# Selective state-space scan gated and combined with a two-expert token mixture

A Trainium2 kernel in raw Bass, and a series of changes to it. Each change is traced through the code, then its result is given.

The kernel takes 2048 tokens in four chunks of 512 and walks each chunk through eight tiles of 128 channels, with four quads of state columns per tile. For each quad, scalar writes the decays into the PSUM tensor `sc`, gpsimd fills one of the four slots of `drive`, vector scans, vector and gpsimd multiply by `c_all`, and PE sums the result into `y_ps`. Between the quads, fifteen expert slots per chunk pass through `x_slot`, `xT_slot` and `y_slot`; those buffers and `res` later serve as `second`, which holds the second gathered expert rows and then, in every chunk but the last, the residual rows. The sync queue moves weights, broadcast rows, slot rows and outputs. Each engine runs its own program, and counting semaphores alone order one engine or transfer against another.

## The inputs

The reference program's inputs, by name, type and shape:

~~~text
L0_attn_hidden_states: float32 [2, 1024, 512]
L0_attn_W_in: float32 [2048, 512]
L0_attn_conv_w: float32 [1024, 4]
L0_attn_conv_b: float32 [1024]
L0_attn_W_x: float32 [64, 1024]
L0_attn_W_dt: float32 [1024, 32]
L0_attn_b_dt: float32 [1024]
L0_attn_A_log: float32 [1024, 16]
L0_attn_D: float32 [1024]
L0_attn_W_out: float32 [512, 1024]
L0_ffn_gate_w: float32 [512, 8]
L0_ffn_expert_w: float32 [8, 512, 512]
~~~

## The kernel

This version passes the check below. Parts that the changes do not touch are left out, as marked.

~~~python
from contextlib import ExitStack
import concourse.bass as bass
from concourse import mybir
F32 = mybir.dt.float32
I32 = mybir.dt.int32
ALU = mybir.AluOpType
ACT = mybir.ActivationFunctionType
AX_X = mybir.AxisListType.X
P = 128
BATCH, SEQ, H = 2, 1024, 512
D_IN, N, K, R, E = 1024, 16, 4, 32, 8
TOK = BATCH * SEQ
TC = 512
NCH = TOK // TC
PER_ROW = SEQ // TC
NT = D_IN // P
HK = H // P
TT = TC // P
NG = 4
NQ = N // NG
CH = P // NG
NR = P // CH
UNITS = NR * NQ
SSM = R + 2 * N
ONES_ROW = 64
RMS_EPS, LN_EPS = 1e-6, 1e-5
LNEXP, SILU = "natural_log_exp_and_others", "silu_and_others"
TILES = NCH * NT
QUADS = NQ * TILES
RING = 4
REP = 16 * NR
SLOTS = 2 * TC // P + E - 1
ROWS = SLOTS * P
POOL_QUADS = (0, 1, 2)
SLOT_STEPS = {2: (0, 1, 2), 3: (3, 4), 4: (5, 6), 5: (7, 8), 6: (9, 10, 11), 7: (12, 13, 14)}
LAST_SLOT_STEPS = {2: (0, 1, 2), 3: (3, 4, 5), 4: (6, 7, 8), 5: (9, 10, 11), 6: (12, 13, 14)}
EARLY_X = {3: 1, 4: 3, 5: 5, 6: 7}
LATE_X = {2: 0, 3: 2, 4: 4, 5: 6}
def slots_at(c, t):
    return (SLOT_STEPS if c < NCH - 1 else LAST_SLOT_STEPS).get(t, ())
def early_x(c, t):
    return EARLY_X.get(t) if c < NCH - 1 else None
def late_x(c, t):
    return LATE_X.get(t) if c < NCH - 1 else None
def pool_pairs(m):
    return len(POOL_QUADS) * (m // NQ) + sum(q in POOL_QUADS for q in range(m % NQ))
def dve_pairs(m):
    return m - pool_pairs(m)
def kept_states(m):
    c, rest = divmod(m, NQ * NT)
    kept = 2 * NQ * NT * ((c + 1) // 2)
    return kept + (2 * rest if c % PER_ROW < PER_ROW - 1 else 0)
def scan_moe(nc, x, wx_in, wg_in, wdt_in, wxp, wring, gate_w, means, a_log, conv_w, conv_b, d_skip,
             token_ids, route_consts, bc_dram, rep_rows, xn_rows, order, slot_rows, out):
    with ExitStack() as ctx:
        def sb(name, *shape, dtype=F32):
            return ctx.enter_context(nc.sbuf_tensor(name, [P, *shape], dtype))
        def ps(name, *shape):
            return ctx.enter_context(nc.psum_tensor(name, [P, *shape], F32))
        def sem(name):
            return ctx.enter_context(nc.semaphore(name))
        xnT = sb("xnT", HK, TOK)
        drive = sb("drive", RING, NR, TC)
        rep = sb("rep", 2, NR, 2, TC)
        w_ring = sb("w_ring", 2, HK, H)
        w_x = sb("w_x", HK, P)
        w_g = sb("w_g", HK, P)
        w_dt = sb("w_dt", NT, P)
        w_ssm = sb("w_ssm", NT, SSM)
        w_gate = sb("w_gate", HK, CH)
        mean_w = sb("mean_w", SSM)
        eps = sb("eps", 1)
        xy = sb("xy", 2, NT, TC)
        gate = sb("gate", TC)
        moe = sb("moe", TT, H)
        b_all, c_all = sb("b_all", NQ, TC), sb("c_all", NQ, TC)
        x_pad = sb("x_pad", TC + K - 1)
        halo = sb("halo", NT, K - 1)
        no_halo = sb("no_halo", K - 1)
        t_e, t_w, t_l = sb("t_e", TC), sb("t_w", TC), sb("t_l", TC)
        dtu = sb("dtu", 2, TC)
        dt, u = dtu[:, 0, :], dtu[:, 1, :]
        dt_in = sb("dt_in", TC)
        x_slot = sb("x_slot", H)
# ... lines 85 to 88 left out
        a_neg = sb("a_neg", NT * UNITS)
        cw, cb, dsk = sb("cw", NT * K), sb("cb", NT), sb("dsk", NT)
        ident = sb("ident", P)
        stack = sb("stack", CH)
        diag = sb("diag", P)
        tok_ids = sb("tok_ids", 16, dtype=I32)
        row1, row2 = sb("row1", 16, dtype=I32), sb("row2", 16, dtype=I32)
        p1, p2 = sb("p1", 16), sb("p2", 16)
        e_row = sb("e_row", NCH * SLOTS, dtype=I32)
        slot_tok = sb("slot_tok", NCH * SLOTS, dtype=I32)
        spare = [moe[:, i, :] for i in range(TT)]
        ident_i, stats, mv = spare[0][:, 0:P], spare[1][:, 0:96], spare[1][:, 96:128]
        stats, mv = stats.rearrange("p (k f) -> p k f", f=6), mv.rearrange("p (k f) -> p k f", f=2)
        nv, nl, nr, nt_, m1 = (spare[1][:, 128 + 16 * k:144 + 16 * k] for k in range(5))
        logit, rank, cmp_ = (spare[2][:, 128 * k:128 * (k + 1)].rearrange("p (t e) -> p t e", e=E) for k in range(3))
        first, both, pos = (spare[0][:, 128 * k:128 * (k + 1)].rearrange("p (t e) -> p t e", e=E) for k in (1, 2, 3))
        ahead, sel = (spare[1][:, 128 * k:128 * (k + 1)].rearrange("p (t e) -> p t e", e=E) for k in (2, 3))
        count, tiles, tile0, tile1 = (spare[2][:, 384 + 32 * k:416 + 32 * k].rearrange("p (c e) -> p c e", e=E)
                                      for k in range(4))
        consts = spare[3][:, 0:2 * P + SLOTS]
        before, ones, slot_no = consts[:, 0:P], consts[:, P:2 * P], consts[:, 2 * P:2 * P + SLOTS]
        r1, r2, e1, e2, e_no = (spare[3][:, lo:lo + n] for lo, n in ((288, 16), (304, 16), (320, 16), (336, 16), (352, 60)))
        logit_T, past = res, res[:, 0:NCH * SLOTS * E].rearrange("p (c j e) -> p c j e", j=SLOTS, e=E)
        x_in = rep[:, :, :, :, :].rearrange("p a r k t -> p (a r k) t")
        x_w = drive[:, 0:2, :, :].rearrange("p s r t -> p (s r) t")
        second = [x_slot[:, :], xT_slot[:, :, :].rearrange("p k m -> p (k m)"), y_slot[:, :], res[:, :]]
        sc = ps("sc_ps", NR, TC)
        y_ps, x_ps, dt_ps, f_ps = ps("y_ps", TC), ps("x_ps", TC), ps("dt_ps", TC), ps("f_ps", TC)
        def x_bank(j):
            return sc[:, 2, :] if j < NT and j % 2 else x_ps[:, :]
        def out_bank(c, i):
            if c < NCH - 1:
                return x_ps[:, :] if i % 2 == 0 else f_ps[:, :]
            return (x_ps[:, :], dt_ps[:, :], f_ps[:, :], sc[:, 0, :])[i]
        def gate_bank(c, t):
            return x_ps if t == NT - 1 and c < NCH - 1 else dt_ps
        def residual(c, i):
            return second[i] if c < NCH - 1 else b_all[:, i, :]
        s_const = sem("s_const")
        s_x = [sem(f"s_x{g}") for g in range(NCH)]
        s_xw = sem("s_xw")
        s_wx, s_wg = sem("s_wx"), sem("s_wg")
        s_wdt = sem("s_wdt")
        s_dtu = sem("s_dtu")
        s_wr = [sem(f"s_wr{s}") for s in range(2)]
        s_bc0 = sem("s_bc0")
        s_b = [sem(f"s_b{q}") for q in range(NQ)]
        s_c = [sem(f"s_c{q}") for q in range(NQ)]
        s_rep = [sem(f"s_rep{a}") for a in range(2)]
        s_wo = [sem("s_wo0"), sem("s_wo1")]
        s_res = [sem(f"s_res{i}") for i in range(TT)]
        s_out = sem("s_out")
        id_zero, id_ok = sem("id_zero"), sem("id_ok")
        stack_ok = sem("stack_ok")
        a_exp, a_ok = sem("a_exp"), sem("a_ok")
        dve_link, act_link = sem("dve_link"), sem("act_link")
        ln_v, ln_r = sem("ln_v"), sem("ln_r")
        xn_ok = sem("xn_ok")
        tr_mm, tr_ev = sem("tr_mm"), sem("tr_ev")
        lgT_mm, lgT_ok, lg_mm = sem("lgT_mm"), sem("lgT_ok"), sem("lg_mm")
        lg_d, lg_e = sem("lg_d"), sem("lg_e")
        pick_ok, pos_mm = sem("pick_ok"), sem("pos_mm")
        slot_ok, prob_ok = sem("slot_ok"), sem("prob_ok")
        tok_zero = sem("tok_zero")
        s_zero, s_xn = sem("s_zero"), sem("s_xn")
        s_scat, s_list = sem("s_scat"), sem("s_list")
        s_gx = sem("s_gx")
        xt_mm, xt_ev = sem("xt_mm"), sem("xt_ev")
        s_ys = sem("s_ys")
        s_pair = [sem(f"s_pair{i}") for i in range(TT)]
        scaled, comb_ok = sem("scaled"), sem("comb_ok")
        diag_ok, skip_mm = sem("diag_ok"), sem("skip_mm")
        x_mm, x_ev = sem("x_mm"), sem("x_ev")
        pad_ok, tap_ok, halo_ok = sem("pad_ok"), sem("tap_ok"), sem("halo_ok")
        conv_ok, x_ok = sem("conv_ok"), sem("x_ok")
        g_mm, g_ok = sem("g_mm"), sem("g_ok")
        ssm_mm, sq_ok, mean_mm = sem("ssm_mm"), sem("sq_ok"), sem("mean_mm")
        ssm_r, dtin_ok = sem("ssm_r"), sem("dtin_ok")
        dt_mm = sem("dt_mm")
        abs_ok, exp_ok, ln_ok = sem("abs_ok"), sem("exp_ok"), sem("ln_ok")
        sp_ok, dt_ok, dt_cp = sem("sp_ok"), sem("dt_ok"), sem("dt_cp")
        decay_ok, drive_ok, scan_ok = sem("decay_ok"), sem("drive_ok"), sem("scan_ok")
        state_ok = sem("state_ok")
        low_ok, high_ok, pool_ok = sem("low_ok"), sem("high_ok"), sem("pool_ok")
        sum_ok = sem("sum_ok")
        gated = sem("gated")
        f_mm, f_ev = sem("f_mm"), sem("f_ev")
        moe_ok = sem("moe_ok")
        o_mm, o_mul, o_add = sem("o_mm"), sem("o_mul"), sem("o_add")
        x_t = x.rearrange("(n p) h -> n p h", p=P)
        out_t = out.rearrange("(n p) h -> n p h", p=P)
        w_rows = wring.rearrange("e p k m -> (e p) k m")
        block = ctx.enter_context(nc.Block())
        def column(t, q, r):
            return t * UNITS + q * NR + r
        def high_done(eng, m):
            if m % NQ in POOL_QUADS:
                eng.wait_ge(pool_ok, pool_pairs(m + 1))
            else:
                eng.wait_ge(high_ok, dve_pairs(m + 1))
        def rep_landed(eng, k):
            eng.wait_ge(s_rep[k % 2], REP * (k // 2 + 1))
        @block.sync
        def _(sp):
            for i in range(TT):
                sp.dma_start(x_in[:, i, :], x_t[i]).then_inc(s_x[0], 16)
            sp.dma_start(x_w[:, :, :].rearrange("p t (k m) -> p t k m", k=HK),
                         wx_in.rearrange("t p k m -> p t k m")).then_inc(s_xw, 16)
# ... lines 197 to 201 left out
            for g in range(1, NCH):
                for i in range(TT):
                    sp.dma_start(x_in[:, g * TT + i, :], x_t[g * TT + i]).then_inc(s_x[g], 16)
            def load_w_g(n):
                if n:
                    sp.wait_ge(g_mm, n)
                sp.dma_start(w_g[:, :, :], wg_in[n % NT]).then_inc(s_wg, 16)
            def load_w_x(j):
                if j > NT:
                    sp.wait_ge(x_mm, j)
                sp.dma_start(w_x[:, :, :], wx_in[j % NT]).then_inc(s_wx, 16)
# ... lines 213 to 222 left out
            def load_order(c):
                sp.wait_ge(s_scat, 16 * 2 * TT * (c + 1))
                sp.dma_start(slot_tok[:, SLOTS * c:SLOTS * (c + 1)],
                             order[c].rearrange("(j p) o -> p (j o)", p=P),
                             allow_slow_non_contiguous=True).then_inc(s_list, 16)
            def load_expert(c, j):
                if j >= 2:
                    sp.wait_ge(f_mm, SLOTS * c + j - 1)
                row = sp.value_load(e_row[0:1, SLOTS * c + j:SLOTS * c + j + 1], min_val=0, max_val=P * (E - 1))
                sp.dma_start(w_ring[:, j % 2, :, :], w_rows[bass.ds(row, P), :, :]).then_inc(s_wr[j % 2], 16)
            def load_w_out(c):
                sp.wait_ge(f_mm, SLOTS * (c + 1))
                for slot, half in ((1, 0), (0, 1)):
                    sp.dma_start(w_ring[:, slot, :, :], wring[E + half]).then_inc(s_wr[slot], 16)
            def store_slot(c, j):
                m = SLOTS * c + j
                sp.wait_ge(f_ev, m + 1)
                sp.dma_start(slot_rows[c][P * j:P * (j + 1), :], y_slot[:, :]).then_inc(s_ys, 16)
            def keep_rows(k):
                sp.wait_ge(dt_ok, k + 1)
                sp.wait_ge(dt_cp, k + 1)
                if k >= 2:
                    rep_landed(sp, k - 2)
                sp.dma_start(rep_rows[k % 2], dtu[:, :, :].rearrange("p k t -> p (k t)")).then_inc(s_dtu, 16)
            def spread(k):
                sp.wait_ge(s_dtu, 16 * (k + 1))
                if k >= 2:
                    sp.wait_ge(decay_ok, UNITS * (k - 1))
                    sp.wait_ge(drive_ok, NQ * (k - 1))
                for r in range(NR):
                    rows = rep_rows[k % 2, CH * r:CH * (r + 1), :].rearrange("c (o f) -> c o f", o=1)
                    sp.dma_start(rep[:, k % 2, r, :, :].rearrange("p k t -> p (k t)"),
                                 rows.broadcast_to([CH, NG, 2 * TC])).then_inc(s_rep[k % 2], 16)
            def store_rows(c):
                sp.wait_ge(dtin_ok, c + 1)
                sp.dma_start(bc_dram[c], dt_in[R:R + 2 * N, :]).then_inc(s_bc0, 16)
            def spread_rows(c, q, k, dst, done):
                rows = bc_dram[c, k:k + N, :].rearrange("(o g q) t -> q o g t", o=1, q=NQ)[q]
                sp.dma_start(dst[:, q, :], rows.broadcast_to([CH, NG, TC])).then_inc(done[q], 16)
            def spread_b(c, q):
                if q == 0:
                    sp.wait_ge(s_bc0, 16 * (c + 1))
                if c:
                    sp.wait_ge(drive_ok, NQ * (NT * c - 1) + q + 1)
                spread_rows(c, q, 0, b_all, s_b)
            def spread_c(c, q):
                if c:
                    m = NQ * (NT * c - 1) + q
                    sp.wait_ge(low_ok, m + 1)
                    high_done(sp, m)
                spread_rows(c, q, N, c_all, s_c)
            def store(c, i):
                k = TT * c + i
                sp.wait_ge(o_add, k + 1)
                sp.dma_start(out_t[k], moe[:, i, :]).then_inc(s_out, 16)
            def load_residual(c, i):
                k = TT * c + i
                if c < NCH - 1:
                    sp.wait_ge(comb_ok, k + 1)
                sp.dma_start(residual(c, i), x_t[k]).then_inc(s_res[i], 16)
            store_rows(0)
            for q in range(NQ):
                spread_b(0, q)
            keep_rows(0)
            sp.wait_ge(s_xn, 16 * 16)
            sp.wait_ge(tr_mm, 16)
            spread(0)
            for q in range(NQ):
                spread_c(0, q)
            load_order(0)
            load_expert(0, 0)
            load_expert(0, 1)
            for n in range(TILES):
                c, t = divmod(n, NT)
                slots = slots_at(c, t)
                chunk_end = t == NT - 1 and c < NCH - 1
                if t and slots_at(c, t - 1):
                    j = slots_at(c, t - 1)[-1]
                    store_slot(c, j)
                    if j + 2 < SLOTS:
                        load_expert(c, j + 2)
                if c and t == 0:
                    store_slot(c - 1, SLOTS - 1)
                if chunk_end:
                    store_rows(c + 1)
                    for q in range(NQ):
                        spread_b(c + 1, q)
                    spread_c(c + 1, 0)
                if c and t == 0:
                    spread_c(c, 2)
                    spread_c(c, 3)
                    load_w_out(c - 1)
                    load_order(c)
                if n + 1 < TILES and not chunk_end:
                    keep_rows(n + 1)
                if early_x(c, t) is not None and early_x(c, t) < NT - 1:
                    load_w_x(NT * (c + 1) + early_x(c, t) + 1)
                if n + 1 < TILES:
                    load_w_g(n + 1)
                if n + 1 < TILES and not chunk_end:
                    spread(n + 1)
                if c and t == 1:
                    for i in range(TT):
                        load_residual(c - 1, i)
                if c and t == 2:
                    store(c - 1, 0)
                    store(c - 1, 1)
                    sp.wait_ge(o_mm, TT * c)
                    load_expert(c, 0)
                    load_expert(c, 1)
# ... lines 333 to 362 left out
        def _(pool):
            pool.memset(ident_i[:, :], 0.0).then_inc(id_zero, 1)
            pool.wait_ge(id_zero, 1)
            pool.affine_select(out=ident[:, :], in_=ident_i[:, :], compare_op=ALU.not_equal, fill=1.0, base=0,
                               pattern=[[-1, P]], channel_multiplier=1).then_inc(id_ok, 1)
            pool.memset(slot_tok[:, :], 0).then_inc(tok_zero, 1)
            def put_in_order(c, lo, hi):
                for k in range(TT * c + lo, TT * c + hi):
                    for row in (row1, row2):
                        pool.indirect_dma_start(order[c][:, :], bass.IndirectOffsetOnAxis(ap=row[:, k:k + 1], axis=0),
                                                tok_ids[:, k:k + 1], None).then_inc(s_scat, 16)
            def gather_slot(c, j):
                m = SLOTS * c + j
                if c and j == 0:
                    pool.wait_ge(o_add, TT * (c - 1) + 1)
                if m:
                    pool.wait_ge(xt_mm, m)
                if j == 0:
                    pool.wait_ge(s_list, 16 * (c + 1))
                pool.indirect_dma_start(x_slot[:, :], None, xn_rows[:, :],
                                        bass.IndirectOffsetOnAxis(ap=slot_tok[:, m:m + 1], axis=0)).then_inc(s_gx, 16)
            def gather_pairs(c, lo, hi):
                if lo == 0:
                    pool.wait_ge(s_ys, 16 * SLOTS * (c + 1))
                    if c:
                        pool.wait_ge(s_out, 16 * TT * c)
                for i in range(lo, hi):
                    k = TT * c + i
                    for dst, row in ((moe[:, i, :], row1), (second[i], row2)):
                        pool.indirect_dma_start(dst, None, slot_rows[c][:, :],
                                                bass.IndirectOffsetOnAxis(ap=row[:, k:k + 1], axis=0)).then_inc(s_pair[i], 16)
            def drives(m):
                n, q = divmod(m, NQ)
                if n >= TILES:
                    return
                c, t = divmod(n, NT)
                if m >= RING:
                    pool.wait_ge(sum_ok, m - RING + 1)
                if q == 0:
                    rep_landed(pool, n)
                if t == 0:
                    pool.wait_ge(s_b[q], 16 * (c + 1))
                pool.tensor_tensor(drive[:, m % RING, :, :], rep[:, n % 2, :, 1, :],
                                   b_all[:, q:q + 1, :].broadcast_to([P, NR, TC]), ALU.mult).then_inc(drive_ok, 1)
            def high_products(m):
                n, q = divmod(m, NQ)
                if q not in POOL_QUADS:
                    return
                c, t = divmod(n, NT)
                pool.wait_ge(scan_ok, NR * (m + 1))
                if c % PER_ROW < PER_ROW - 1:
                    pool.wait_ge(state_ok, kept_states(m) + 2)
                if t == 0:
                    pool.wait_ge(s_c[q], 16 * (c + 1))
                pool.tensor_tensor(drive[:, m % RING, 2:4, :], drive[:, m % RING, 2:4, :],
                                   c_all[:, q:q + 1, :].broadcast_to([P, 2, TC]), ALU.mult).then_inc(pool_ok, 1)
            def add_residual(c, i):
                k = TT * c + i
                pool.wait_ge(o_mul, k + 1)
                pool.wait_ge(s_res[i], 16 * (c + 1))
                pool.tensor_tensor(moe[:, i, :], moe[:, i, :], residual(c, i), ALU.add).then_inc(o_add, 1)
            pool.wait_ge(slot_ok, 1)
            pool.wait_ge(s_const, 16 * 9)
            pool.wait_ge(s_zero, 16 * NCH)
            put_in_order(0, 0, TT)
            pool.wait_ge(x_mm, NT)
            drives(0)
            drives(1)
            for n in range(TILES):
                c, t = divmod(n, NT)
                slots = slots_at(c, t)
                drives(NQ * n + 2)
                if c and t == 0:
                    gather_pairs(c - 1, 0, 2)
                if c < NCH - 1 and t == 1:
                    put_in_order(c + 1, 0, 2)
                high_products(NQ * n)
                drives(NQ * n + 3)
                if c and t == 0:
                    gather_pairs(c - 1, 2, TT)
                if c < NCH - 1 and t == 1:
                    put_in_order(c + 1, 2, TT)
                if len(slots) > 1:
                    gather_slot(c, slots[1])
                high_products(NQ * n + 1)
                drives(NQ * n + 4)
                if len(slots) > 2:
                    gather_slot(c, slots[2])
                if c and t == 1:
                    add_residual(c - 1, 0)
                if c and t == 2:
                    add_residual(c - 1, 3)
                high_products(NQ * n + 2)
                drives(NQ * n + 5)
                if c and t == 1:
                    add_residual(c - 1, 1)
                    add_residual(c - 1, 2)
                if t < NT - 1 and slots_at(c, t + 1):
                    gather_slot(c, slots_at(c, t + 1)[0])
                if c == NCH - 1 and t == NT - 2:
                    gather_pairs(c, 0, TT)
            for i in range(TT):
                add_residual(NCH - 1, i)
        @block.scalar
        def _(act):
            links = [0]
            act.preload_act_table_set(LNEXP)
            def link(ins):
                links[0] += 1
                ins.then_inc(act_link, 1)
                act.wait_ge(act_link, links[0])
            def copy_transposed(tiles):
                for k in tiles:
                    act.wait_ge(tr_mm, k + 1)
                    act.copy(xnT[:, :, P * k:P * (k + 1)],
                             sc[:, k % 2, :].rearrange("p (k t) -> p k t", k=HK)).then_inc(tr_ev, 1)
            def copy_x(j):
                c, t = divmod(j, NT)
                if j:
                    act.wait_ge(conv_ok, j)
                    act.wait_ge(halo_ok, j)
                pad = halo[:, t, :] if c % PER_ROW else no_halo[:, :]
                act.activation(x_pad[:, 0:K - 1], pad, ACT.Copy).then_inc(pad_ok, 1)
                act.wait_ge(x_mm, j + 1)
# ... lines 487 to 492 left out
            def silu_x(j):
                c, t = divmod(j, NT)
                act.wait_ge(conv_ok, j + 1)
                if c >= 2:
                    act.wait_ge(o_mm, TT * (c - 1))
                act.activation(xy[:, c % 2, t, :], x_bank(j), ACT.Silu).then_inc(x_ok, 1)
# ... lines 499 to 521 left out
            def softplus(k):
                act.wait_ge(dt_mm, k + 1)
                if k:
                    act.wait_ge(dt_ok, k)
                act.activation(t_e[:, :], dt_ps[:, :], ACT.Abs).then_inc(abs_ok, 1)
                act.wait_ge(abs_ok, k + 1)
                act.activation(t_e[:, :], t_e[:, :], ACT.Exp, scale=-1.0).then_inc(exp_ok, 1)
                act.wait_ge(exp_ok, k + 1)
                act.activation(t_w[:, :], t_e[:, :], ACT.Identity, bias=1.0)
                act.activation(t_l[:, :], t_e[:, :], ACT.Ln, bias=1.0).then_inc(ln_ok, 1)
            def keep_dt(k):
                act.wait_ge(dt_ok, k + 1)
                if k:
                    act.wait_ge(s_dtu, 16 * k)
                act.copy(dt, dt_ps[:, :]).then_inc(dt_cp, 1)
            def keep_states(m, h):
                n, q = divmod(m, NQ)
                c, t = divmod(n, NT)
                if c % PER_ROW == PER_ROW - 1:
                    return
                lo = column(t, q, 2 * h)
                if h and q in POOL_QUADS:
                    last = drive[:, m % RING, 2:4, TC - 1]
                else:
                    last = sc[:, 2 * h:2 * h + 2, TC - 1]
                act.activation(state[:, lo:lo + 2], last, ACT.Copy).then_inc(state_ok, 1)
            def decays(m, h):
                n, q = divmod(m, NQ)
                if n >= TILES:
                    return
                t = n % NT
                if m:
                    if h == 0:
                        act.wait_ge(low_ok, m)
                    elif (m - 1) % NQ in POOL_QUADS:
                        act.wait_ge(scan_ok, NR * m)
                    else:
                        act.wait_ge(high_ok, dve_pairs(m))
                    keep_states(m - 1, h)
                    if (m - 1) // (NQ * NT) % PER_ROW < PER_ROW - 1:
                        act.wait_ge(state_ok, kept_states(m - 1) + h + 1)
                if q == 0 and h == 0:
                    rep_landed(act, n)
                for r in (2 * h, 2 * h + 1):
                    lo = column(t, q, r)
                    act.activation(sc[:, r, :], rep[:, n % 2, r, 0, :], ACT.Exp,
                                   scale=a_neg[:, lo:lo + 1]).then_inc(decay_ok, 1)
            def copy_slot_T(c, j):
                m = SLOTS * c + j
                act.wait_ge(xt_mm, m + 1)
                if m:
                    act.wait_ge(f_mm, m)
                act.copy(xT_slot[:, :, :], f_ps[:, :].rearrange("p (k t) -> p k t", k=HK)).then_inc(xt_ev, 1)
            def copy_slot_y(c, j):
                m = SLOTS * c + j
                act.wait_ge(f_mm, m + 1)
                if m:
                    act.wait_ge(s_ys, 16 * m)
                act.copy(y_slot[:, :], f_ps[:, :]).then_inc(f_ev, 1)
            def diagonal(n):
                if n:
                    act.wait_ge(skip_mm, n)
                act.activation(diag[:, :], ident[:, :], ACT.Copy, scale=dsk[:, n % NT:n % NT + 1]).then_inc(diag_ok, 1)
            def silu_gate(n):
                c, t = divmod(n, NT)
                act.wait_ge(g_mm, n + 1)
                if n:
                    act.wait_ge(gated, n)
                act.activation(gate[:, :], gate_bank(c, t)[:, :], ACT.Silu).then_inc(g_ok, 1)
            def scale_first(c):
                if c == 0:
                    act.wait_ge(prob_ok, 1)
                for i in range(TT):
                    act.wait_ge(s_pair[i], 16 * 2 * (c + 1))
                    act.activation(moe[:, i, :], moe[:, i, :], ACT.Copy,
                                   scale=p1[:, TT * c + i:TT * c + i + 1]).then_inc(scaled, 1)
            def silu_moe(c, lo, hi):
                act.wait_ge(comb_ok, TT * c + hi)
                act.activation(moe[:, lo:hi, :], moe[:, lo:hi, :], ACT.Silu).then_inc(moe_ok, hi - lo)
            def rms(c):
                act.wait_ge(ssm_mm, c + 1)
                if c:
                    act.wait_ge(dt_ok, NT * c)
                act.activation(t_e[0:SSM, :], dt_ps[0:SSM, :], ACT.Square).then_inc(sq_ok, 1)
            def rms_root(c):
                act.wait_ge(mean_mm, c + 1)
                link(act.activation(t_w[0:SSM, :], x_ps[0:SSM, :], ACT.Ln, bias=eps[0:SSM, 0:1]))
                act.activation(t_w[0:SSM, :], t_w[0:SSM, :], ACT.Exp, scale=-0.5).then_inc(ssm_r, 1)
            rms(0)
            rms_root(0)
            softplus(0)
            keep_dt(0)
            softplus(1)
            act.wait_ge(a_ok, 1)
            decays(0, 0)
            for n in range(TILES):
                c, t = divmod(n, NT)
                m = NQ * n
                slots = slots_at(c, t)
                early, late = early_x(c, t), late_x(c, t)
                chunk_end = t == NT - 1 and c < NCH - 1
                rms_tile = t == NT - 2 and c < NCH - 1
                decays(m, 1)
                if chunk_end:
                    softplus(n + 1)
                elif t < NT - 1:
                    keep_dt(n + 1)
                if t and len(slots_at(c, t - 1)) > 1:
                    copy_slot_y(c, slots_at(c, t - 1)[-1])
# ... lines 631 to 682 left out
        def _(dve):
            links = [0]
            def link(ins):
                links[0] += 1
                ins.then_inc(dve_link, 1)
                dve.wait_ge(dve_link, links[0])
            def newton(v, r, t):
                link(dve.tensor_tensor(t, v, r, ALU.mult))
                link(dve.tensor_tensor(t, t, r, ALU.mult))
                link(dve.tensor_scalar(t, t, -0.5, 1.5, ALU.mult, ALU.add))
                link(dve.tensor_tensor(r, r, t, ALU.mult))
# ... lines 694 to 710 left out
            def normalise(count, lo, hi):
                dve.wait_ge(ln_r, count)
                newton(nv[:, lo:hi], nr[:, lo:hi], nt_[:, lo:hi])
                for k in range(lo, hi):
                    dve.tensor_scalar(x_in[:, k, :], x_in[:, k, :], mv[:, k, 0:1], nr[:, k:k + 1],
                                      ALU.subtract, ALU.mult).then_inc(xn_ok, 1)
# ... lines 717 to 787 left out
            def route_weights():
                dve.wait_ge(lg_e, 1)
                for pick, e_sum in ((first, e1), (both, e2)):
                    link(dve.tensor_tensor(sel[:, :, :], pick[:, :, :], logit[:, :, :], ALU.mult))
                    link(dve.tensor_reduce(e_sum, sel[:, :, :], AX_X, ALU.add))
                link(dve.tensor_tensor(r1, e1, e2, ALU.add))
                link(dve.reciprocal(r1, r1))
                link(dve.tensor_tensor(p1[:, :], e1, r1, ALU.mult))
                dve.tensor_tensor(p2[:, :], e2, r1, ALU.mult).then_inc(prob_ok, 1)
            def convolve(j):
                t = j % NT
                dve.wait_ge(tap_ok, j + 1)
                for k in range(1, K):
# ... lines 801 to 803 left out
                    if k < K - 1:
                        link(tap)
                    else:
                        tap.then_inc(conv_ok, 1)
            dve.wait_ge(dve_link, links[0])
# ... lines 809 to 829 left out
            def scans(m, h):
# ... lines 831 to 837 left out
                for r in (2 * h, 2 * h + 1):
                    lo = column(t, q, r)
                    to = drive[:, m % RING, r, :] if h and q in POOL_QUADS else sc[:, r, :]
                    dve.wait_ge(decay_ok, NR * m + r + 1)
                    dve.tensor_tensor_scan(to, sc[:, r, :], drive[:, m % RING, r, :],
                                           state[:, lo:lo + 1] if follows else 0.0,
                                           ALU.mult, ALU.add).then_inc(scan_ok, 1)
            def products(m, h):
                n, q = divmod(m, NQ)
                c, t = divmod(n, NT)
                dve.wait_ge(scan_ok, NR * m + 2 * h + 2)
                if t == 0 and h == 0:
                    dve.wait_ge(s_c[q], 16 * (c + 1))
                dve.tensor_tensor(drive[:, m % RING, 2 * h:2 * h + 2, :], sc[:, 2 * h:2 * h + 2, :],
                                  c_all[:, q:q + 1, :].broadcast_to([P, 2, TC]),
                                  ALU.mult).then_inc(high_ok if h else low_ok, 1)
            def high(m):
                if m % NQ not in POOL_QUADS:
                    products(m, 1)
            def gate_tile(n):
                c, t = divmod(n, NT)
                dve.wait_ge(sum_ok, NQ * (n + 1))
                dve.wait_ge(g_ok, n + 1)
                dve.tensor_tensor(xy[:, c % 2, t, :], y_ps[:, :], gate[:, :], ALU.mult).then_inc(gated, 1)
            def combine(c):
                for i in range(TT):
                    k = TT * c + i
                    dve.wait_ge(scaled, k + 1)
                    dve.scalar_tensor_tensor(out=moe[:, i, :], in0=second[i], scalar=p2[:, k:k + 1], in1=moe[:, i, :],
                                             op0=ALU.mult, op1=ALU.add).then_inc(comb_ok, 1)
            def out_tile(c, i):
                k = TT * c + i
                dve.wait_ge(o_mm, k + 1)
                dve.wait_ge(moe_ok, k + 1)
                dve.tensor_tensor(moe[:, i, :], out_bank(c, i), moe[:, i, :], ALU.mult).then_inc(o_mul, 1)
# ... lines 873 to 937 left out
        def _(pe):
            pe.wait_ge(id_ok, 1)
            def transposes(tiles):
                for k in tiles:
                    pe.wait_ge(xn_ok, k + 1)
                    if k >= 2:
                        pe.wait_ge(tr_ev, k - 1)
                    for h in range(HK):
                        last = pe.transpose(sc[:, k % 2, P * h:P * (h + 1)], x_in[:, k, P * h:P * (h + 1)],
                                            ident[:, :])
                    last.then_inc(tr_mm, 1)
            def router_logits():
                for h in range(HK):
                    for c in range(NCH):
                        last = pe.matmul(f_ps[CH * c:CH * (c + 1), :], w_gate[:, h, :],
                                         xnT[:, h, TC * c:TC * (c + 1)], start=(h == 0), stop=(h == HK - 1))
                last.then_inc(lgT_mm, 1)
            def turn_logits():
                pe.wait_ge(lgT_ok, 1)
                for j in range(TT):
                    last = pe.transpose(sc[:, 3, P * j:P * (j + 1)], logit_T[:, P * j:P * (j + 1)], ident[:, :])
                last.then_inc(lg_mm, 1)
            def count_pairs():
                pe.wait_ge(pick_ok, 1)
                for k, m in enumerate((before, ones)):
                    last = pe.matmul(y_ps[:, P * k:P * (k + 1)], m, both[:, :, :].rearrange("p t e -> p (t e)"),
                                     start=True, stop=True)
                last.then_inc(pos_mm, 1)
            def project_x(j, w):
                c, t = divmod(j, NT)
                for h in range(HK):
                    last = pe.matmul(x_bank(j), w(h), xnT[:, h, TC * c:TC * (c + 1)],
                                     start=(h == 0), stop=(h == HK - 1))
                last.then_inc(x_mm, 1)
            def next_x(j):
                c, t = divmod(j, NT)
                pe.wait_ge(s_wx, 16 * (j - NT + 1))
                pe.wait_ge(x_ok, j)
                if t == 0:
                    pe.wait_ge(dtin_ok, c)
                    if c >= 2:
                        pe.wait_ge(o_mul, TT * (c - 1))
                project_x(j, lambda h: w_x[:, h, :])
            def add_ssm(c, t):
                pe.wait_ge(x_ok, NT * c + t + 1)
                mm = pe.matmul(dt_ps[0:SSM, :], w_ssm[:, t, :], xy[:, c % 2, t, :], start=(t == 0), stop=(t == NT - 1))
                if t == NT - 1:
                    mm.then_inc(ssm_mm, 1)
            def means_of(c):
                pe.wait_ge(sq_ok, c + 1)
                pe.wait_ge(x_ok, NT * (c + 1))
                pe.matmul(x_ps[0:SSM, :], mean_w[0:SSM, :], t_e[0:SSM, :], start=True, stop=True).then_inc(mean_mm, 1)
# ... lines 990 to 1000 left out
            def gate_in(n):
# ... lines 1002 to 1005 left out
                if gate_bank(c, t) is x_ps:
                    pe.wait_ge(dtin_ok, c + 2)
                else:
                    pe.wait_ge(dt_ok, min(n + 2, TILES))
                    pe.wait_ge(dt_cp, min(n + 2, TILES))
# ... lines 1011 to 1014 left out
            def turn_slot(c, j):
                m = SLOTS * c + j
                pe.wait_ge(s_gx, 16 * (m + 1))
                if m:
                    pe.wait_ge(f_ev, m)
                if c and j == 0:
                    pe.wait_ge(o_mul, TT * c)
                for h in range(HK):
                    last = pe.transpose(f_ps[:, P * h:P * (h + 1)], x_slot[:, P * h:P * (h + 1)], ident[:, :])
                last.then_inc(xt_mm, 1)
            def expert(c, j):
                m = SLOTS * c + j
                loads = (9 if j % 2 == 0 else 8) * c + j // 2 + 1
                pe.wait_ge(s_wr[j % 2], 16 * loads)
                pe.wait_ge(xt_ev, m + 1)
                for h in range(HK):
                    last = pe.matmul(f_ps[:, :], xT_slot[:, h, :], w_ring[:, j % 2, h, :],
                                     start=(h == 0), stop=(h == HK - 1))
                last.then_inc(f_mm, 1)
            def skip(n):
                c, t = divmod(n, NT)
                pe.wait_ge(diag_ok, n + 1)
                if n:
                    pe.wait_ge(gated, n)
                pe.matmul(y_ps[:, :], diag[:, :], xy[:, c % 2, t, :], start=True, stop=False).then_inc(skip_mm, 1)
            def sums(m):
                pe.wait_ge(low_ok, m + 1)
                high_done(pe, m)
                for r in range(NR):
                    last = pe.matmul(y_ps[CH * r:CH * (r + 1), :], stack[:, :], drive[:, m % RING, r, :],
                                     start=False, stop=(m % NQ == NQ - 1))
                last.then_inc(sum_ok, 1)
            def out_tile(c, i, lo=0, hi=NT):
                k = TT * c + i
                pe.wait_ge(gated, NT * c + hi)
                if c < NCH - 1:
# ... lines 1051 to 1054 left out
                    elif i == 1:
                        pe.wait_ge(f_ev, SLOTS * (c + 1))
                    else:
                        pe.wait_ge(o_mul, k - 1)
                elif lo == 0:
# ... lines 1060 to 1065 left out
                    elif i == 2:
                        pe.wait_ge(f_ev, SLOTS * NCH)
                    else:
                        pe.wait_ge(low_ok, QUADS)
                for t in range(lo, hi):
                    w = xy[:, 1 - c % 2, t, :] if c == NCH - 1 else w_ring[:, 1 - t // HK, t % HK, :]
                    last = pe.matmul(out_bank(c, i), xy[:, c % 2, t, P * i:P * (i + 1)], w,
                                     start=(t == 0), stop=(t == NT - 1))
# ... lines 1074 to 1159 left out
def kernel(**inputs):
    import numpy as np
    import concourse.bacc as bacc
    from concourse.bass_utils import run_bass_kernel_spmd
    v = {k.split("_", 2)[2] if k.startswith("L0") else k: np.asarray(a) for k, a in inputs.items()}
    f = np.float32
    w_in = v["W_in"].reshape(2, NT, P, HK, P).transpose(0, 1, 4, 3, 2)
# ... lines 1167 to 1199 left out
    aps = [nc.dram_tensor(k, a.shape, I32 if a.dtype == np.int32 else F32, kind="ExternalInput").ap()
           for k, a in arrays.items()]
    bc = nc.dram_tensor("bc_rows", (NCH, 2 * N, TC), F32, kind="Internal").ap()
    rep_rows = nc.dram_tensor("rep_rows", (2, P, 2 * TC), F32, kind="Internal").ap()
    xn_rows = nc.dram_tensor("xn_rows", (TOK, H), F32, kind="Internal").ap()
    order = [nc.dram_tensor(f"order{c}", (ROWS, 1), I32, kind="Internal").ap() for c in range(NCH)]
    slot_rows = [nc.dram_tensor(f"slot_rows{c}", (ROWS, H), F32, kind="Internal").ap() for c in range(NCH)]
    out = nc.dram_tensor("out", (TOK, H), F32, kind="ExternalOutput").ap()
# ... lines 1208 to 1211 left out
~~~

## The check

Each version is built for the chip and then run in the instruction-level simulator with its race detector on. The run must end, and the outputs must be finite and agree with the reference within bounds. A version can fail by a data race (a PSUM bank conflict among them), a semaphore race, a deadlock, NaN or inf, wrong values, a read of memory that it has not written, or a refusal by the build. The simulator fills memory that was never written with NaN and refuses most reads of bytes that still belong to an earlier tile.

## Change 1, to the kernel above

~~~diff
--- before.py
+++ after.py
@@ -31,7 +31,7 @@
 REP = 16 * NR
 SLOTS = 2 * TC // P + E - 1
 ROWS = SLOTS * P
-POOL_QUADS = (0, 1, 2)
+POOL_QUADS = ()
 SLOT_STEPS = {2: (0, 1, 2), 3: (3, 4), 4: (5, 6), 5: (7, 8), 6: (9, 10, 11), 7: (12, 13, 14)}
 LAST_SLOT_STEPS = {2: (0, 1, 2), 3: (3, 4, 5), 4: (6, 7, 8), 5: (9, 10, 11), 6: (12, 13, 14)}
 EARLY_X = {3: 1, 4: 3, 5: 5, 6: 7}
~~~

The change empties `POOL_QUADS`, so the upper-half products of every quad now run on vector, as only those of quad 3 did. Two things are to be checked: whether `add_residual`'s reads of `xT_slot` and `y_slot` are ordered before `copy_slot_T` and `copy_slot_y` overwrite those buffers in the next chunk, and whether `scans`, `keep_states`, `decays` and `high_done` agree on where the upper states lie and on the `high_ok` counts.

`add_residual(c - 1, 1)` on gpsimd reads `second[1]`, which is `xT_slot`; scalar's `copy_slot_T(c, 0)` writes it. For c = 1 the copy waits for `xt_mm` at 16 and `f_mm` at 15. Behind `xt_mm`, `turn_slot` needs `s_gx`, and `gather_slot(1, 0)` asks for `o_add` at 1, which is add 0. That gather follows add 1 in program order, but the Trainium skill's GPSIMD page says consecutive Pool instructions are no barrier between the cores. `high_products`, whose `pool_ok` would follow the adds, now returns at `if q not in POOL_QUADS:`. The write can land while add 1 still reads.

`y_slot` has a similar gap: `load_expert(1, 0)` sits behind `store(0, 1)` and `o_add` at 2, leaving add 2 uncovered. `expert` waits for `xt_ev`, so `xT_slot` is overwritten first.

At the second place, `scans` and `keep_states` both pick `sc`, and `dve_pairs(m)` equals m, matching one `high_ok` per quad. That agrees; the race on `xT_slot` stands.

Verdict: it fails with a data race.

Result: the version failed with a data race.

~~~text
RaceCondition: Single-core race (core 0)
WRITE(xT_slot) without proper synchronization with prior op READ(xT_slot) which is Pool instruction #99, but this WRITE is only synchronized with Pool instructions through #98.
Prior Instruction I-2023 :  PL TensorTensor wait:S[s_res1]>=16 out=[dt.float32@moe_set+512:[[2048, 128], [1, 512]]] in=[dt.float32@moe_set+512:[[2048, 128], [1, 512]], dt.float32@xT_slot_set:[[512, 128], [1, 512]]] op=AluOpType.add  update:S[o_add]++1
Current Instruction I-3492 : ACT TensorCopy wait:S[f_mm]>=15 out=[dt.float32@xT_slot_set:[[512, 128], [1, 512]]] in=[dt.float32@f_ps_set:[[512, 128], [1, 512]]]  update:S[xt_ev]++1
~~~

## Change 2, to the kernel above

~~~diff
--- before.py
+++ after.py
@@ -31,7 +31,7 @@
 REP = 16 * NR
 SLOTS = 2 * TC // P + E - 1
 ROWS = SLOTS * P
-POOL_QUADS = (0, 1, 2)
+POOL_QUADS = ()
 SLOT_STEPS = {2: (0, 1, 2), 3: (3, 4), 4: (5, 6), 5: (7, 8), 6: (9, 10, 11), 7: (12, 13, 14)}
 LAST_SLOT_STEPS = {2: (0, 1, 2), 3: (3, 4, 5), 4: (6, 7, 8), 5: (9, 10, 11), 6: (12, 13, 14)}
 EARLY_X = {3: 1, 4: 3, 5: 5, 6: 7}
@@ -571,12 +571,16 @@
                 act.wait_ge(xt_mm, m + 1)
                 if m:
                     act.wait_ge(f_mm, m)
+                if c and j == 0:
+                    act.wait_ge(o_add, TT * (c - 1) + 2)
                 act.copy(xT_slot[:, :, :], f_ps[:, :].rearrange("p (k t) -> p k t", k=HK)).then_inc(xt_ev, 1)
             def copy_slot_y(c, j):
                 m = SLOTS * c + j
                 act.wait_ge(f_mm, m + 1)
                 if m:
                     act.wait_ge(s_ys, 16 * m)
+                if c and j == 0:
+                    act.wait_ge(o_add, TT * (c - 1) + 3)
                 act.copy(y_slot[:, :], f_ps[:, :]).then_inc(f_ev, 1)
             def diagonal(n):
                 if n:
~~~

The change empties `POOL_QUADS`, moving all upper-half products to vector, and adds `o_add` waits to `copy_slot_T` and `copy_slot_y` for the first slot of each later chunk. Two things are to be checked: whether the two `o_add` counts cover the adds that read `xT_slot` and `y_slot`, and whether gpsimd can reach those adds without anything that scalar issues behind the new waits.

Gpsimd issues adds 0, 1 and 2 of chunk c - 1 in tile t = 1 and add 3 in t = 2, each raising `o_add` by one. For c = 1, `copy_slot_T(1, 0)` waits for 2 and `copy_slot_y(1, 0)` for 3. By the Trainium skill's GPSIMD and TensorE pages, each Q7 core is strict FIFO and an instruction completes when all eight are done, so 2 covers add 1 on `xT_slot` and 3 covers add 2 on `y_slot`. Later slots follow: `copy_slot_T` waits for the previous `f_mm`, and `copy_slot_y` for the previous store in `s_ys`.

The new wait in `copy_slot_T` stands behind `xt_mm` at 16. `turn_slot` raises that only after `s_gx`, and `gather_slot(1, 0)` is issued after `add_residual(c - 1, 2)`. Gpsimd has therefore passed every wait of adds 0 to 2. `copy_slot_y` stands behind `expert`, which needs `xt_ev` from that copy, so no circle forms.

With the tuple empty, `dve_pairs(m)` is m, and `high` raises `high_ok` once per quad.

Verdict: it passes the check.

Result: the version passed the check.

## Change 3, to the kernel above

~~~diff
--- before.py
+++ after.py
@@ -136,7 +136,7 @@
         s_c = [sem(f"s_c{q}") for q in range(NQ)]
         s_rep = [sem(f"s_rep{a}") for a in range(2)]
         s_wo = [sem("s_wo0"), sem("s_wo1")]
-        s_res = [sem(f"s_res{i}") for i in range(TT)]
+        s_res = sem("s_res")
         s_out = sem("s_out")
         id_zero, id_ok = sem("id_zero"), sem("id_ok")
         stack_ok = sem("stack_ok")
@@ -279,7 +279,7 @@
                 k = TT * c + i
                 if c < NCH - 1:
                     sp.wait_ge(comb_ok, k + 1)
-                sp.dma_start(residual(c, i), x_t[k]).then_inc(s_res[i], 16)
+                sp.dma_start(residual(c, i), x_t[k]).then_inc(s_res, 16)
             store_rows(0)
             for q in range(NQ):
                 spread_b(0, q)
@@ -419,7 +419,7 @@
             def add_residual(c, i):
                 k = TT * c + i
                 pool.wait_ge(o_mul, k + 1)
-                pool.wait_ge(s_res[i], 16 * (c + 1))
+                pool.wait_ge(s_res, 16 * (k + 1) if c < NCH - 1 else 16 * TT * NCH)
                 pool.tensor_tensor(moe[:, i, :], moe[:, i, :], residual(c, i), ALU.add).then_inc(o_add, 1)
             pool.wait_ge(slot_ok, 1)
             pool.wait_ge(s_const, 16 * 9)
~~~

The change replaces the four `s_res` semaphores with a single one, on which `add_residual` waits for a running count, or for the full total in the last chunk. Two things are to be checked: whether `s_res` at `16 * (k + 1)` shows that load `k` into `second[i]` has fully landed, and whether all last-chunk loads into `b_all` can be issued without waiting on an add that needs the total.

On sync, four `load_residual(c - 1, i)` calls follow one another at t = 1. Each waits only for `comb_ok` at k + 1 and adds 16 to `s_res`; none waits for the load before it. For chunk 0, four transfers can be in flight, lifting `s_res` from 0 to 64, while `add_residual(0, 0)` waits for 16. The Trainium skill's DMA page says that the 16 engines of a 128-partition transfer each post their own +1, and that two DMAs in flight on one semaphore let the later one fill the earlier one's count. Fifteen engines of load 0 plus one of load 1 already make 16. The add can then read `second[0]` with part of its rows still holding expert output. The count does not say which load landed, so this wait races.

In the last chunk `load_residual` skips its `comb_ok` wait and itself waits on no add. The total, `16 * TT * NCH`, is 256, exactly sixteen loads of 16, so it is met only when all have landed. The earlier chunks' running counts are what break.

Verdict: it fails with a semaphore race.

Result: the version failed with a semaphore race.

~~~text
SemaphoreRace: Pool (I-2106) waits for semaphore $125 s_res >= 16, which can be met by SP (I-566) (incremented it to 16) and also by SP (I-572) (incremented it to 64): on hardware the wait may pass after either.
~~~

## Change 4, on top of change 2

~~~diff
--- before.py
+++ after.py
@@ -31,7 +31,7 @@
 REP = 16 * NR
 SLOTS = 2 * TC // P + E - 1
 ROWS = SLOTS * P
-POOL_QUADS = ()
+POOL_QUADS = (0, 1, 2)
 SLOT_STEPS = {2: (0, 1, 2), 3: (3, 4), 4: (5, 6), 5: (7, 8), 6: (9, 10, 11), 7: (12, 13, 14)}
 LAST_SLOT_STEPS = {2: (0, 1, 2), 3: (3, 4, 5), 4: (6, 7, 8), 5: (9, 10, 11), 6: (12, 13, 14)}
 EARLY_X = {3: 1, 4: 3, 5: 5, 6: 7}
~~~

The change restores `POOL_QUADS` to `(0, 1, 2)`, returning those quads' upper-half products to gpsimd, and keeps the `o_add` waits in `copy_slot_T` and `copy_slot_y`. Two things are to be checked: whether gpsimd can reach the awaited `add_residual` calls without scalar work queued behind those waits, and whether `state_ok` holds `high_products` back until `keep_states` has read the last column of `drive`.

In tile t = 1 gpsimd's program runs add 0, `high_products(NQ * n + 2)`, `drives(NQ * n + 5)`, add 1, add 2, then `gather_slot(c, 0)`. For c = 1, scalar meets the wait for `o_add` at 2 only after `xt_mm` reaches 16, which `turn_slot` raises once that gather's `s_gx` is in. Gpsimd is then past every wait ahead of and inside adds 1 and 2, so both counts arrive with no more scalar work. `copy_slot_y` comes later still, behind `expert` and `xt_ev`. Counts 2 and 3 cover the reads of `xT_slot` and `y_slot`.

For quads 0 to 2, `scans` puts the upper states in `drive`, `keep_states(m, 1)` reads column `TC - 1`, and `high_products` overwrites rows 2 and 3 in place. At m = 64, `kept_states(m)` is 64: the lower copy makes 65, the upper 66, and gpsimd waits for 66. Chunks 1 and 3 keep no state and skip the wait. `decays` reaches that upper copy through `scan_ok`, raised by vector, so scalar does not wait for the product that waits for it.

Verdict: it passes the check.

Result: the version passed the check.
